# A change to a kernel

A Trainium2 kernel in Tile. Each change is traced through the code before it is run; then its result is given, and at the end why.

## The inputs

From the reference program:

~~~python
kernel_name = 'mk_conv_seq_d4_conv_nhwc256_5b2b37'
~~~

The reference program's inputs, by name, type and shape:

~~~text
x: float32 [4, 64, 256, 256]
L0_conv_z: float32 [1, 256, 33]
L0_conv_Xw1: float32 [33, 64]
L0_conv_Xb1: float32 [64]
L0_conv_Xw2: float32 [64, 64]
L0_conv_Xb2: float32 [64]
L0_conv_Xw3: float32 [64, 64]
L0_conv_Xb3: float32 [64]
L0_conv_Xwo: float32 [64, 64]
L0_conv_Xfreq: float32 [1, 64]
L0_conv_Yw1: float32 [33, 64]
L0_conv_Yb1: float32 [64]
L0_conv_Yw2: float32 [64, 64]
L0_conv_Yb2: float32 [64]
L0_conv_Yw3: float32 [64, 64]
L0_conv_Yb3: float32 [64]
L0_conv_Ywo: float32 [64, 64]
L0_conv_Yfreq: float32 [1, 64]
L0_conv_bias: float32 [64]
L1_conv_v: float32 [2, 1, 1, 256, 256]
L1_conv_conv_w: float32 [2, 64, 64]
L1_conv_tau: float32 [2, 1, 1, 256, 256]
L2_conv_z: float32 [1, 256, 33]
L2_conv_Xw1: float32 [33, 64]
L2_conv_Xb1: float32 [64]
L2_conv_Xw2: float32 [64, 64]
L2_conv_Xb2: float32 [64]
L2_conv_Xw3: float32 [64, 64]
L2_conv_Xb3: float32 [64]
L2_conv_Xwo: float32 [64, 64]
L2_conv_Xfreq: float32 [1, 64]
L2_conv_Yw1: float32 [33, 64]
L2_conv_Yb1: float32 [64]
L2_conv_Yw2: float32 [64, 64]
L2_conv_Yb2: float32 [64]
L2_conv_Yw3: float32 [64, 64]
L2_conv_Yb3: float32 [64]
L2_conv_Ywo: float32 [64, 64]
L2_conv_Yfreq: float32 [1, 64]
L2_conv_bias: float32 [64]
L3_conv_z: float32 [1, 256, 33]
L3_conv_Xw1: float32 [33, 64]
L3_conv_Xb1: float32 [64]
L3_conv_Xw2: float32 [64, 64]
L3_conv_Xb2: float32 [64]
L3_conv_Xw3: float32 [64, 64]
L3_conv_Xb3: float32 [64]
L3_conv_Xwo: float32 [64, 64]
L3_conv_Xfreq: float32 [1, 64]
L3_conv_Yw1: float32 [33, 64]
L3_conv_Yb1: float32 [64]
L3_conv_Yw2: float32 [64, 64]
L3_conv_Yb2: float32 [64]
L3_conv_Yw3: float32 [64, 64]
L3_conv_Yb3: float32 [64]
L3_conv_Ywo: float32 [64, 64]
L3_conv_Yfreq: float32 [1, 64]
L3_conv_bias: float32 [64]
~~~

## The kernel

This version passes the check below. Parts that the changes do not touch are left out, as marked.

~~~python
import math
from contextlib import ExitStack
import numpy as np
import concourse.bass as bass
import concourse.tile as tile
from concourse import mybir
from concourse._compat import with_exitstack
F32 = mybir.dt.float32
AF = mybir.ActivationFunctionType
ALU = mybir.AluOpType
PSUM = bass.MemoryType.PSUM
DRAM = bass.MemoryType.DRAM
P = 128
B, C, N = 4, 64, 256
ROW = 64
BLOCKS = N // ROW
HALF = N // 2
EMB, ORDER = 33, 64
CONV = ("L0_conv_", "L2_conv_", "L3_conv_")
NL = len(CONV)
PERIOD = N + ROW
ITEMS = 3
SPAN = ITEMS * PERIOD
REPEATS = 20
COPIES = 2 * REPEATS * ITEMS
FIRST = 4
GROUPS = 2
NB = B // GROUPS
CI = 4 // NB
M = CI * NB
ROUNDS = C // CI
HALVES = 2 * ROUNDS
STEPS = C
FULL = 2
A_PIECES = 2 * BLOCKS + 2
C_PIECES = 4 * BLOCKS + 2
AHEAD = 3
SHRINK = (1, 2, 3, 5, 6, 10, 11, 12, 14, 15)
W = 2 * N
PAIR = 2 * 2 * ROUNDS * NB * W + NB * W
IMAGES = (GROUPS, NB, ROUNDS, CI, BLOCKS, ROW, N)
TO_ROUNDS = (0, 2, 1, 5, 3, 4, 6)
INV_2PI = float(np.float32(1.0 / (2.0 * math.pi)))
ROUND = 12582912.0
C1 = 6.28125
C2 = float(np.float32(round((2.0 * math.pi - C1) * 2**21) / 2**21))
C3 = float(np.float32(2.0 * math.pi - C1 - C2))
PI = float(np.nextafter(np.float32(math.pi), np.float32(0.0)))
@with_exitstack
def conv_haar_kernel(
    ctx: ExitStack, tc: tile.TileContext, x, zT, w1, wbd, cols, wo, decay, wo_first, decay_first, bias, forward, inverse, wrow, pack, v, v_rows, out
):
    nc = tc.nc
    ctx.enter_context(tc.manual_schedule())
    const = ctx.enter_context(tc.tile_pool(name="const", bufs=1))
    dram = ctx.enter_context(tc.tile_pool(name="dram", bufs=1, space=DRAM))
    def coefficients(name):
        return dram.tile([CI, STEPS // 2, PAIR], F32, tag=name, name=name)
    coef = [coefficients(f"coef{g}") for g in range(GROUPS)]
    mixed = [coefficients(f"mixed{g}") for g in range(GROUPS)]
    unshrunk = coefficients("unshrunk")
    filt = [dram.tile([ROUNDS, 2, REPEATS, ITEMS, PERIOD], F32, tag=f"filt{l}", name=f"filt{l}") for l in range(NL)]
    def pool(name, bufs, stack=ctx, **kw):
        return stack.enter_context(tc.tile_pool(name=name, bufs=bufs, reuse_waits="tile", **kw))
    ac = pool("ac", 2)
    acps = pool("acps", 4, space=PSUM)
    def big(tag, name, bufs):
        return ac.tile([P, 2 * M, N], F32, tag=tag, name=name, bufs=bufs)
    def blocks(images):
        return images.rearrange("p (i k) j -> p i k j", i=2)
    rings = [acps]
    asked = [0]
    def banks(name):
        ring = rings[asked[0] % len(rings)]
        asked[0] += 1
        return [ring.tile([P, 2, N], F32, tag="ps", name=f"{name}_{r}") for r in range(2)]
    def load_x(t):
        grp, r = divmod(t, ROUNDS)
        xs = big("in", f"x_{t}", 3)
        n = CI if grp == 0 else 2 * M
        for k in range(0, 2 * M, n):
            nc.sync.dma_start(xs[:, k : k + n], x[grp, r, :, k : k + n])
        return xs
    def load_toeplitz(l, t):
        both = ac.tile([P, SPAN - ROW], F32, tag="toep", name=f"toep{l}_{t}", bufs=4)
        for r in range(2):
            start = filt[l].offset + (t % ROUNDS * 2 + r) * REPEATS * SPAN
            src = bass.AP(filt[l].tensor, start, [[SPAN - 4, 16], [SPAN - 1, 4], [1, SPAN - ROW]])
            nc.sync.dma_start(both[r * ROW : (r + 1) * ROW], src)
        return both
    early = ctx.enter_context(ExitStack())
    mp = early.enter_context(tc.tile_pool(name="mlp", bufs=1))
    mps = early.enter_context(tc.tile_pool(name="mlp_ps", bufs=2, space=PSUM))
    rings += [acps, pool("wide", 2, early, space=PSUM)]
    def constant(name, src, shape):
        t = mp.tile(shape, F32, tag=name, name=f"{name}_sb")
        nc.sync.dma_start(t, src)
        return t
    z_sb = constant("z", zT, [EMB, NL, N])
    w1_sb = constant("w1", w1, [EMB, NL, P])
    cols_sb = constant("cols", cols, [P, NL, 4])
    wbd_sb = [constant("wbd0", wbd[:, 0], [P, 2, P])]
# ... lines 103 to 106 left out
    def network(ls):
        n = len(ls)
        st = {}
        def part(name, width=N, bufs=1):
            return mp.tile([P, n, width], F32, tag=f"{name}{n}", name=f"{name}{ls[0]}", bufs=bufs)
        def product(d):
            ps = st["ps"] = mps.tile([P, n, N], F32, tag="ps", name=f"mlp_ps{ls[0]}{d}")
            for e, l in enumerate(ls):
                if d == 0:
                    nc.tensor.matmul(ps[:, e, :], w1_sb[:, l, :], z_sb[:, l, :], start=True, stop=True)
                else:
                    nc.tensor.matmul(ps[:, e, :], wbd_sb[l][:, d - 1, :], st["h"][:, e, :], start=True, stop=True)
        def shift(d):
            u, k, ps = part("u"), part("k"), st["ps"]
            for e, l in enumerate(ls):
                nc.vector.tensor_scalar(
                    u[:, e, :], ps[:, e, :], cols_sb[:, l, d : d + 1], cols_sb[:, l, 3:4], ALU.add, ALU.mult
                )
            st["u"], st["k"] = u, k
        def reduce(step):
            u, k = st["u"], st["k"]
            if step == 0:
                nc.vector.tensor_scalar(k, u, INV_2PI, ROUND, ALU.mult, ALU.add)
            elif step == 1:
                nc.vector.tensor_scalar(k, k, ROUND, None, ALU.subtract)
            elif step < 5:
                nc.vector.scalar_tensor_tensor(u, k, -(C1, C2, C3)[step - 2], u, ALU.mult, ALU.add)
            else:
                nc.vector.tensor_scalar(u, u, PI, -PI, ALU.min, ALU.max)
        def sine():
            st["h"] = part("h", bufs=2)
            nc.scalar.activation(st["h"], st["u"], AF.Sin)
        def repeated(r):
            ps = mps.tile([COPIES, N], F32, tag="ps", name=f"mlp_first{r}")
            nc.tensor.matmul(ps, wo_first_sb[:, r], st["h"][:, 0], start=True, stop=True)
            t = repeats[r]
            nc.vector.tensor_tensor(t[:, :N], ps, decay_first_sb[:, r], ALU.mult)
            nc.sync.dma_start(filt[0][r].rearrange("h c k e -> (h c k) e"), t)
        def last(e, k):
            l = ls[e]
            if k == 0:
                filters[l] = mp.tile([HALVES, ITEMS, PERIOD], F32, tag=f"padded{l}", name=f"padded{l}")
                nc.vector.memset(filters[l], 0.0)
            ps = st[l, k] = mps.tile([HALVES, N], F32, tag="ps", name=f"mlp_out{l}_{k}")
            nc.tensor.matmul(ps, wo_sb[:, l, k], st["h"][:, e, :], start=True, stop=True)
        def decayed(e, k):
            l = ls[e]
            nc.vector.tensor_tensor(filters[l][:, k, :N], st[l, k], decay_sb[:, k], ALU.mult)
        pieces = []
        for d in range(3):
            pieces += [lambda d=d: product(d), lambda d=d: shift(d), *(lambda k=k: reduce(k) for k in range(6)), sine]
        if ls == [0]:
            pieces += [lambda r=r: repeated(r) for r in range(2)]
            pieces += [lambda r=r: first_toep.append(load_toeplitz(0, r)) for r in range(2)]
            pieces += [lambda r=r: repeated(r) for r in range(2, FIRST)]
        ends = [(f, e, k) for e in range(n) for k in range(ITEMS) for f in (last, decayed)]
        return pieces + [lambda f=f, e=e, k=k: f(e, k) for f, e, k in ends]
    filters = {}
    first_toep = []
    repeats = [mp.tile([COPIES, PERIOD], F32, tag=f"first{r}", name=f"first{r}") for r in range(FIRST)]
    for t in repeats:
        nc.gpsimd.memset(t, 0.0)
    def spread(l, begin, end, parts):
        def put(copies):
            at = slice(2 * begin, 2 * end)
            src = filters[l][at].rearrange("p k e -> p (k e)").unsqueeze(1)
            to = filt[l].rearrange("t h c k e -> (t h) c (k e)")[at, copies]
            nc.sync.dma_start(to, src.to_broadcast([2 * (end - begin), copies.stop - copies.start, SPAN]))
        n = REPEATS // parts
        return [lambda c=c: put(slice(c * n, (c + 1) * n)) for c in range(parts)]
    first_x = [load_x(0)]
    forward_sb = const.tile([P, ROW], F32, tag="forward", name="forward_sb")
    nc.sync.dma_start(forward_sb, forward)
    inverse_sb = const.tile([P, ROW], F32, tag="inverse", name="inverse_sb")
    nc.sync.dma_start(inverse_sb, inverse)
    wrow_sb = const.tile([P, N], F32, tag="wrow", name="wrow_sb")
    nc.sync.dma_start(wrow_sb, wrow.partition_broadcast(P))
    bias_sb = const.tile([P, NL * C], F32, tag="bias", name="bias_sb")
    nc.sync.dma_start(bias_sb, bias.partition_broadcast(P))
    for p in network([0]):
        p()
    rest = []
    rest.append(lambda: wbd_sb.extend(constant(f"wbd{l}", wbd[:, l], [P, 2, P]) for l in (1, 2)))
    rest += network([1, 2])
    rest += spread(1, 0, ROUNDS, 10) + spread(2, 0, ROUNDS, 10)
    TILES = [(r, c) for r in range(2) for c in range(2)]
    def half(r):
        return slice(r * ROW, (r + 1) * ROW)
    def toeplitz(ps, data, t, j):
        for k in range(BLOCKS):
            for r, c in TILES:
                nc.tensor.matmul(
                    ps[r][half(c), j % 2, k * ROW :],
                    data[half(r), c, k, bass.ts(j, ROW)],
                    t(r, c)[:, : N - k * ROW],
                    start=k == 0,
                    stop=k == BLOCKS - 1,
                    tile_position=(r * ROW, c * ROW),
                )
    def haar(ps, pairs, matrix):
        for r, c in TILES:
            nc.tensor.matmul(
                ps[r][half(c)].rearrange("p h k -> p (h k)"),
                matrix[half(r)],
                pairs(r, c).rearrange("p h k -> p (h k)"),
                start=True,
                stop=True,
                tile_position=(r * ROW, c * ROW),
            )
    def filters_x(toep):
        return lambda r, c: toep[half(r), c * PERIOD : c * PERIOD + N]
    def filters_y(toep):
        return lambda r, c: toep[half(r), CI * PERIOD :]
    def forward_free(src, dst, name):
        cur, half = src, HALF
        whole = dst.rearrange("p n (k q) -> p n k q", k=BLOCKS)
        to = dst.rearrange("p n (k q) -> p (n k) q", k=BLOCKS)
        while half > 0:
            sums = nxt = None
            if half > 1:
                nxt = ac.tile([P, 2 * M, half], F32, tag=f"h{half}", name=f"{name}{half}", bufs=1)
# ... lines 228 to 244 left out
            half //= 2
    def diffs(src, half):
        if half < BLOCKS:
            return src.rearrange("p n (k q) -> p n k q", k=BLOCKS)[:, :, half : 2 * half, 0]
        m = half // BLOCKS
        return src.rearrange("p n (k q) -> p (n k) q", k=BLOCKS)[:, :, m : 2 * m]
    def scales(src):
        half = 2
        while half < N:
# ... lines 254 to 256 left out
    def inverse_free(src, dst, name, engine):
        blocks = src.rearrange("p n (k q) -> p n k q", k=BLOCKS)
        cur, half = blocks[:, :, 0:1, 0], 1
        while half < N:
            o = dst
            if half < HALF:
                o = ac.tile([P, 2 * M, 2 * half], F32, tag=f"h{2 * half}", name=f"{name}{2 * half}", bufs=1)
# ... lines 264 to 278 left out
    waiting = []
    def later(op):
        waiting.append(op)
    def flush():
        ops = list(waiting)
        waiting.clear()
        for op in ops:
            op()
    def run(ops, count):
        for _ in range(count):
            next(ops, None)
    def all_rows(grp_tile, r, images, joined):
        parts = images.rearrange("(m q) (h n) k -> q m h (n k)", q=2, h=2)
        n = NB * W
        pairs = []
        for q in range(2):
            for h in (slice(0, 2),) if joined else (slice(0, 1), slice(1, 2)):
                at = grp_tile.offset + ((h.start * 2 + q) * ROUNDS + r) * n
                rows = [[PAIR, P // 2], [2 * ROUNDS * n, h.stop - h.start], [1, n]]
                pairs.append((bass.AP(grp_tile.tensor, at, rows), parts[q][:, h]))
        return pairs
    def phase_a():
        total = GROUPS * ROUNDS
        st = [dict() for _ in range(total)]
        def filters(t):
            if t < total:
                st[t]["toep"] = first_toep[t] if t < len(first_toep) else load_toeplitz(0, t)
        def load(t):
            if t < total:
                st[t]["x"] = first_x[t] if t < len(first_x) else load_x(t)
        def rows(t, j):
            s = st[t]
            if j == 0:
                s["y"] = big("t0", f"ay_{t}", 2)
            if j % 2 == 0:
                s["ps"] = banks(f"a1ps{j}_{t}")
            toeplitz(s["ps"], blocks(s["x"]), filters_x(s["toep"]), j)
            if j % 2:
                for r, ps in enumerate(s["ps"]):
                    y = blocks(s["y"])[:, r, j - 1 : j + 1]
                    later(lambda y=y, ps=ps: nc.scalar.copy(y, ps))
        def columns(t, j):
            s = st[t]
            if j == 0:
                s["x1"] = big("m0", f"x1_{t}", 2)
            if j % 2 == 0:
                s["ps2"] = banks(f"a2ps{j}_{t}")
            toeplitz(s["ps2"], blocks(s["y"]), filters_y(s["toep"]), j)
            if j % 2:
                for e, ps in enumerate(s["ps2"]):
                    later(lambda e=e, ps=ps: residual(t, e, j, ps))
            if j == BLOCKS - 1:
                s["fw"] = big("m1", f"fw_{t}", 2)
                s["ops"] = forward_free(s["x1"], s["fw"], f"f{t}_")
        def residual(t, e, j, ps):
# ... lines 334 to 336 left out
            nc.vector.scalar_tensor_tensor(to, old, bias_sb[:, c : c + 1], ps, ALU.mult, ALU.add)
        def product(t, bp):
            s = st[t]
            if bp == 0:
                s["f"] = big("out", f"f_{t}", 2)
            two = banks(f"a3ps{bp}_{t}")
            fw = blocks(s["fw"])
            haar(two, lambda r, c: fw[half(r), c, 2 * bp : 2 * bp + 2], forward_sb)
            for b, ps in enumerate(two):
                f = s["f"][:, 4 * bp + 2 * b : 4 * bp + 2 * b + 2]
                w = wrow_sb.unsqueeze(1).to_broadcast([P, 2, N])
                later(lambda f=f, ps=ps, w=w: nc.vector.tensor_tensor(f, ps, w, ALU.mult))
        def store(t):
            for to, f in all_rows(coef[t // ROUNDS], t % ROUNDS, st[t]["f"], t >= ROUNDS):
                nc.sync.dma_start(to, f)
            st[t].clear()
        middle = BLOCKS + 2
        def piece(t, j):
            flush()
            if t == 0 and j == 0:
                filters(0)
                filters(1)
                load(0)
                load(1)
            if t == 0 and j < BLOCKS:
                copies[j]()
            if j == 2:
                filters(t + 2)
            if j < middle and 1 < t:
                run(st[t - 2]["ops"], 3 if j < BLOCKS else 2)
            if j < BLOCKS:
                if t < total:
                    rows(t, j)
            elif j < middle:
                if 2 < t:
                    product(t - 3, j - BLOCKS)
            elif 0 < t <= total:
                columns(t - 1, j - middle)
            if j == middle + 1 and t > 2:
                store(t - 3)
            if j == A_PIECES - 1:
                load(t + 2)
        copies = spread(0, FIRST, ROUNDS, BLOCKS)
        pieces = [lambda t=t, j=j: piece(t, j) for t in range(total) for j in range(A_PIECES)]
        last = [lambda: [piece(total, j) for j in range(BLOCKS + 1)]]
        last += [lambda j=j: piece(total, j) for j in range(BLOCKS + 1, A_PIECES)]
        last += [lambda bp=bp: (flush(), product(total - 2, bp)) for bp in range(2)]
        t = total - 1
        end = [lambda: (flush(), run(st[t]["ops"], 16), store(t - 1))]
        end += [lambda bp=bp: (flush(), product(t, bp)) for bp in range(2)]
        end.append(lambda: (flush(), store(t)))
        return pieces, last, end
    def phase_b(grp):
        units = 2 * STEPS
        mixers = []
        def raw(u):
            return grp == GROUPS - 1 and u % 2 == 1 and FULL <= u // 2 < STEPS
        st = [dict() for _ in range(STEPS)]
        un = [dict() for _ in range(units)]
        pieces = []
        def step_of(ap, s, images):
            n = NB * W
            at = ap.offset + s // 2 * PAIR + s % 2 * P // CI * n
            rows = bass.AP(ap.tensor, at, [[n, P // CI], [STEPS // 2 * PAIR, CI], [1, n]])
            return rows, images.rearrange("p b w -> p (b w)")
        def load_f(s):
            if s >= STEPS:
                return
            d = st[s]
            d["f"] = bp.tile([P, NB, W], F32, tag="ft", name=f"ft_{grp}_{s}", bufs=4)
            rows, f = step_of(coef[grp], s, d["f"])
            nc.sync.dma_start(f, rows)
        def load_v(s):
# ... lines 410 to 413 left out
            def fetch(first, count, tag):
                n = 2 * count * W
                t = bp.tile([P, count, 2, W], F32, tag=tag, name=f"{tag}_{grp}_{first}_{s}", bufs=3)
                at = v.offset + s * P * 4 * W + first * 2 * W
                nc.sync.dma_start(t.rearrange("p i k w -> p (i k w)"), bass.AP(v.tensor, at, [[4 * W, P], [1, n]]))
                d["v"] += [t[:, i, 0] for i in range(count)]
                d["tau"] += [t[:, i, 1] for i in range(count)]
            fetch(0, 2 if grp < GROUPS - 1 else 1, "v")
            if grp == GROUPS - 1 and not raw(2 * s + 1):
                fetch(1, 1, "raw")
        def four(name, at, b):
            tiles = [st[s][name] for s in range(2)]
            tiles.append(bp.tile([P, NB, W], F32, tag="m", name=f"spare_{name}_{grp}_{b}", bufs=3))
            return [t[at, b, bass.ts(h, N)] for t in tiles for h in range(2)]
        def join(image):
            a, b, c, d, t, u = four("f", half(image), image)
            op = nc.vector.tensor_tensor
            op(t, a, b, ALU.add)
            op(b, a, b, ALU.subtract)
            op(u, c, d, ALU.add)
# ... lines 434 to 438 left out
        def part():
# ... lines 440 to 447 left out
            op(d, b, d, ALU.subtract)
            op(b, t, u, ALU.subtract)
        def mix(u):
            s, i = divmod(u, 2)
            un[u]["f4"] = bps.tile([P, NB, W], F32, tag="f4", name=f"f4_{grp}_{u}", bufs=1)
            for b in range(NB):
                for r in range(2):
                    q = r ^ b
                    nc.tensor.matmul(
                        un[u]["f4"][half(q), b, :],
                        mixers[0][half(r), bass.ts(i, C)],
                        st[s]["f"][half(r), b],
                        start=True,
                        stop=True,
                        tile_position=(r * ROW, q * ROW),
                    )
        def both(u, name):
            return st[u // 2][name][u % 2].unsqueeze(1).to_broadcast([P, NB, W])
        def multiply(u):
            if raw(u):
                t = st[u // 2]["raw"] = bp.tile([P, NB, W], F32, tag="raw", name=f"raw_{grp}_{u}", bufs=3)
                nc.vector.tensor_copy(t, un[u]["f4"])
                return
            un[u]["x"] = bp.tile([P, NB, W], F32, tag="x", name=f"x_{grp}_{u}", bufs=2)
            nc.vector.tensor_tensor(un[u]["x"], un[u]["f4"], both(u, "v"), ALU.mult)
        def sign(u):
            if raw(u):
                return
            un[u]["m"] = bp.tile([P, NB, W], F32, tag="m", name=f"m_{grp}_{u}", bufs=3)
            nc.scalar.activation(un[u]["m"], un[u]["x"], AF.Sign)
        def magnitude(u):
            if raw(u):
                return
            un[u]["a"] = bps.tile([P, NB, W], F32, tag="a", name=f"a_{grp}_{u}", bufs=1)
            nc.scalar.activation(un[u]["a"], un[u]["x"], AF.Abs)
        def less(u):
            if raw(u):
                return
            nc.vector.tensor_tensor(un[u]["a"], un[u]["a"], both(u, "tau"), ALU.subtract)
        def threshold(u):
            if raw(u):
                return
            nc.vector.scalar_tensor_tensor(un[u]["m"], un[u]["a"], 0.0, un[u]["m"], ALU.max, ALU.mult)
        def exchange(s):
            st[s]["other"] = bp.tile([P, W], F32, tag="other", name=f"other_{grp}_{s}", bufs=2)
            for q in range(2):
                nc.scalar.copy(st[s]["other"][half(q)], st[s]["f"][half(1 - q), 1])
        def add(u):
            s, i = divmod(u, 2)
            if raw(u):
                un[u].clear()
                return
            m = un[u]["m"]
            if i:
                nc.gpsimd.tensor_tensor(st[s]["g"], st[s]["g"], m, ALU.add)
            else:
                g = st[s]["g"] = bp.tile([P, NB, W], F32, tag="gt", name=f"gt_{grp}_{s}", bufs=3)
                nc.gpsimd.tensor_tensor(g[:, 0], m[:, 0], st[s]["f"][:, 0], ALU.add)
                nc.gpsimd.tensor_tensor(g[:, 1], m[:, 1], st[s]["other"], ALU.add)
            un[u].clear()
        def store(s):
            to, g = step_of(mixed[grp], s, st[s]["g"])
            nc.sync.dma_start(to, g)
            st[s].clear()
        def store_raw(s):
            if s < FULL:
                t = st[s]["raw"] = bp.tile([P, NB, W], F32, tag="raw", name=f"none_{grp}_{s}", bufs=3)
                nc.gpsimd.memset(t, 0.0)
            to, g = step_of(unshrunk, s, st[s]["raw"])
            nc.sync.dma_start(to, g)
        def piece(u, j):
            s, i = divmod(u, 2)
            if j == 0:
                if u < units:
                    multiply(u)
                if 0 < u <= units:
                    less(u - 1)
                if 1 < u <= units + 1:
                    add(u - 2)
                if i == 0 and s == 3:
                    part()
                    store(0)
                    store(1)
                if i == 0 and s > 3 and not raw(2 * s - 3):
                    store(s - 2)
                if i and raw(2 * s - 1):
                    store(s - 1)
            elif j == 1:
                if u + 1 < units:
                    mix(u + 1)
                if u < units:
                    sign(u)
                if i and s < STEPS and grp == GROUPS - 1:
                    store_raw(s)
                if 0 < u <= units:
                    threshold(u - 1)
                if i == 0 and s > 0:
                    load_v(s + 2)
                    load_f(s + 3)
            else:
                if u < units:
                    magnitude(u)
                if i == 0 and s < STEPS:
                    exchange(s)
        def start():
            mixers.append(bp.tile([P, P], F32, tag="mix", name=f"mix_{grp}", bufs=1))
            nc.sync.dma_start(mixers[0], pack)
            for s in range(4):
                load_f(s)
            for s in range(3):
                load_v(s)
        pieces += [start] + [lambda: None] * 10 + [lambda: [join(b) for b in range(NB)], lambda: mix(0)]
        for u in range(units + 2):
            for j in range(3):
                pieces.append(lambda u=u, j=j: piece(u, j))
        pieces.append(lambda: piece(units + 2, 0))
        return pieces
    def phase_c():
        total = GROUPS * ROUNDS
        alone = total - ROUNDS
        st = [dict() for _ in range(total)]
        def load(t):
            if t >= total:
                return
            st[t]["g"] = big("in", f"g_{t}", 3)
            st[t]["scales"] = scales(st[t]["g"])
            for rows, g in all_rows(mixed[t // ROUNDS], t % ROUNDS, st[t]["g"], False):
                nc.sync.dma_start(g, rows)
        def load_raw(t):
            if alone <= t < total:
                r = st[t]["raw"] = late["sb"].tile([P, 2 * M, N], F32, tag="raw", name=f"raw_{t}", bufs=2)
                for rows, to in all_rows(unshrunk, t % ROUNDS, r, False):
                    nc.sync.dma_start(to, rows)
        def load_rows():
            late["rows"] = late["sb"].tile([P, 2, 2, W], F32, tag="rows", name="rows")
# ... lines 583 to 588 left out
        def shrink(t, k):
# ... lines 590 to 592 left out
            def split(name, h):
                return s[name].rearrange("p (s b h) k -> p s b (h k)", s=2, b=NB)[:, h]
            def rows(k, h):
                return late["rows"][:, k, h].unsqueeze(1).to_broadcast([P, NB, W])
            h, op = divmod(SHRINK.index(k), 5) if k in SHRINK else (0, -1)
            if op == 0:
                if h == 0:
                    s["shrunk"] = late["sb"].tile([P, 2 * M, N], F32, tag="shrunk", name=f"shrunk_{t}", bufs=2)
                s["x"] = late["ps"].tile([P, NB, W], F32, tag="x", name=f"x_{t}_{h}")
# ... lines 602 to 611 left out
        def scaled(t, count):
            if count and 1 < t < total:
                run(st[t]["scales"], count)
        def filters(t, l):
            if t < total:
                st[t]["toep", l] = load_toeplitz(l, t)
# ... lines 618 to 626 left out
        def step(t, count):
            if t < total:
                run(st[t]["ops"], count)
        def product(t, h):
            if t >= total:
                return
            s = st[t]
            if h == 0:
                s["y"] = big("m1", f"z_{t}", 2)
            two = banks(f"c0ps{h}_{t}")
            ci = s["ci"].rearrange("p (s b h) k -> p s b h k", s=2, b=2)
            haar(two, lambda r, c: ci[half(r), h, c], inverse_sb)
            for e, ps in enumerate(two):
                z = blocks(s["y"])[:, e, 2 * h : 2 * h + 2]
                copy = nc.vector.tensor_copy if e and t >= alone else nc.scalar.copy
                later(lambda z=z, ps=ps, copy=copy: copy(z, ps))
        def rows(t, l, j):
            s = st[t]
            if j == 0:
                s["half", l] = big("t0", f"ch{l}_{t}", 2)
            if j % 2 == 0:
                s["ps", l] = banks(f"c{l}r{j}_{t}")
            toeplitz(s["ps", l], blocks(s["y"]), filters_x(s["toep", l]), j)
            if j % 2:
                for r, ps in enumerate(s["ps", l]):
                    y = blocks(s["half", l])[:, r, j - 1 : j + 1]
                    later(lambda y=y, ps=ps: nc.scalar.copy(y, ps))
        def columns(t, l, j):
            s = st[t]
            if j == 0:
                s["new"] = big("out", f"o_{t}", 2) if l == 2 else big("m0", f"cy_{t}", 2)
            if j % 2 == 0:
                s["ps", l] = banks(f"c{l}c{j}_{t}")
            toeplitz(s["ps", l], blocks(s["half", l]), filters_y(s["toep", l]), j)
            if j % 2:
                new, old = blocks(s["new"]), blocks(s["y"])
                for e, ps in enumerate(s["ps", l]):
                    later(lambda e=e, ps=ps: residual(t, l, e, j, new, old, ps))
            if j == BLOCKS - 1:
                s["y"] = s["new"]
        def residual(t, l, e, j, new, old, ps):
# ... lines 668 to 670 left out
            if l == 2 and t == total - 1:
                nc.sync.dma_start(blocks(out[t // ROUNDS, t % ROUNDS])[:, e, j - 1 : j + 1], to)
        def store(t):
            if t < total - 1:
                n = 2 * CI if t < alone else CI
                for k in range(0, 2 * M, n):
                    nc.sync.dma_start(out[t // ROUNDS, t % ROUNDS][:, k : k + n], st[t]["y"][:, k : k + n])
            st[t].clear()
        R1, C2, R2, C1 = 0, BLOCKS + 1, 2 * BLOCKS + 1, 3 * BLOCKS + 2
        def piece(t, j):
            flush()
            if j == 0:
                if t == 0:
                    load(2)
                sums(t + 2)
            if j == (BLOCKS if t == 0 else 1):
                load(t + 3)
            if j == 2:
                filters(t + 1, 1)
            if j == C2 + BLOCKS + 1 and t > 1:
                store(t - 2)
            if j == R2 + BLOCKS:
                filters(t, 2)
            first = t == alone - AHEAD
            if t >= alone - AHEAD:
                if j == 0 and first:
                    load_raw(alone)
                    load_rows()
                if j == 2 and first:
                    scale_rows()
                if j == BLOCKS + 1:
                    load_raw(t + AHEAD + 1)
                shrink(t + AHEAD, j - 2 * first)
            if R1 <= j < R1 + BLOCKS:
                if t < total:
                    rows(t, 1, j - R1)
            elif C2 <= j < C2 + BLOCKS:
                if 1 < t:
                    columns(t - 2, 2, j - C2)
            elif R2 <= j < R2 + BLOCKS:
                if 0 < t <= total:
                    rows(t - 1, 2, j - R2)
            elif j >= C1:
                if t < total:
                    columns(t, 1, j - C1)
            else:
                product(t + 1, int(j > BLOCKS))
            if t == 0:
                scaled(3, 2 * (2 * BLOCKS <= j < C1))
                scaled(2, int(j > 0))
            else:
                scaled(t + 3, {8: 3, 9: 2, 15: 1, 16: 1}.get(j, 0))
            if j > 0:
                step(t + 2, 1)
        def start():
            load(0)
            load(1)
            filters(0, 1)
            sums(0)
            sums(1)
        before = [start] + [lambda t=t: step(t, 4) for t in range(2) for _ in range(4)]
        haar_first = [lambda h=h: (flush(), product(0, h)) for h in range(2)]
        pieces = [lambda t=t, j=j: piece(t, j) for t in range(total + 2) for j in range(C_PIECES)]
        pieces.append(lambda: (flush(), store(total - 1)))
        return before, haar_first, pieces
    def beside(main, side, lead, tail, weights=(1,)):
        weights = [weights[k % len(weights)] for k in range(len(main))]
        all_of = sum(weights[lead : len(main) - tail])
        done = 0
        for k, p in enumerate(main):
            p()
            want = len(side) * sum(weights[lead : k + 1]) // max(1, all_of)
            for q in side[done:want]:
                q()
            done = max(done, want)
    late = {}
    (a, a_last, a_end), (c_before, c_first, c) = phase_a(), phase_c()
    cut_a, cut_c = (ROUNDS + 2) * A_PIECES + BLOCKS + 4, (ROUNDS - AHEAD) * C_PIECES
    beside(a[:cut_a], rest, 2, 3 * A_PIECES)
    early.close()
    rings[:] = [acps]
    during = ctx.enter_context(ExitStack())
    bp = pool("b", 2, during)
    bps = pool("bps", 2, during, space=PSUM)
    beside(a[cut_a : -2 * A_PIECES], phase_b(0), 2, 0)
    a, head = a[-2 * A_PIECES :], A_PIECES + BLOCKS
    beside(a[:head], c_before[:1], A_PIECES - 1, 0)
    beside(a[head:], c_before[1:5], 0, 2)
    beside(a_last, c_before[5:], 0, 5)
    during.close()
    bp = pool("b2", 2, during)
    bps = pool("bps2", 2, during, space=PSUM)
    mid = 3 * BLOCKS + 2
    main = c_first + a_end[:1] + c[:BLOCKS] + c[mid:C_PIECES] + a_end[1:] + c[BLOCKS:mid] + c[C_PIECES:cut_c]
    beside(main, phase_b(1), len(c_first) + len(a_end) + 2 * BLOCKS, 0)
    during.close()
    rings[:] = [acps, acps, pool("wide2", 2, space=PSUM)]
    late["sb"] = pool("late", 1)
    late["ps"] = pool("late_ps", 1, space=PSUM)
    beside(c[cut_c:], [], 0, 0)
def _haar(n):
    m = np.eye(n)
# ... lines 773 to 780 left out
    at = np.zeros((BLOCKS, ROW), np.int64)
    for k in range(BLOCKS):
        at[k, 0] = k
# ... lines 784 to 787 left out
def _decay():
    t = np.linspace(0.0, 1.0, N, dtype=np.float32)[None, :]
    deltas = np.linspace(math.log(0.01) / 1.5, math.log(0.01) / 0.3, C, dtype=np.float32)[:, None]
    d = np.exp(-t * np.abs(deltas)).astype(np.float32)
    return np.concatenate([d, d / np.float32(2 * N)], axis=0)
def _blocks(a, b):
    m = np.zeros((2 * ORDER, 2 * ORDER), np.float32)
    m[:ORDER, :ORDER] = a
    m[ORDER:, ORDER:] = b
    return m
def kernel(**inputs):
# ... lines 799 to 807 left out
    def by_block(name):
        return ordered(name)[1].reshape(BLOCKS, ROW, N).transpose(1, 0, 2).reshape(ROW, BLOCKS * N)
    def by_row(name):
        m = ordered(name)
        m = m.reshape(2, 2, 2, ROW // 2, 2, N).transpose(3, 1, 4, 0, 2, 5)
        return m.reshape(STEPS, 2, 2, W)
    signs = np.sign(full)[order][:ROW, :ROW]
    signs[0] = 1.0
    scaled = signs * w[order][:ROW, None] / math.sqrt(N)
    signs = signs * w[order][:ROW, None]
    pack = a["L1_conv_conv_w"].transpose(2, 0, 1).reshape(C, P)
    v = np.stack([by_row("v"), by_row("tau")], axis=3)
    filters = [[[r * CI, r * CI + 1, C + r * CI + h] for h in range(2)] for r in range(ROUNDS)]
    filters = np.array(filters).reshape(HALVES, ITEMS)
    first = np.repeat(filters.reshape(ROUNDS, 2, 1, ITEMS)[:FIRST], REPEATS, axis=2).reshape(FIRST, COPIES)
    wo = [_blocks(a[p + "Xwo"], a[p + "Ywo"]) for p in CONV]
    arrays = {
        "x": f(a["x"].reshape(IMAGES).transpose(TO_ROUNDS).reshape(GROUPS, ROUNDS, P, CI * BLOCKS, N)),
        "zT": f(np.stack([a[p + "z"].reshape(N, EMB).T for p in CONV], axis=1)),
        "w1": f(np.stack([np.concatenate([a[p + "Xw1"], a[p + "Yw1"]], axis=1) for p in CONV], axis=1)),
        "wbd": f(
            np.stack(
                [np.stack([_blocks(a[p + "X" + w], a[p + "Y" + w]) for w in ("w2", "w3")], axis=1) for p in CONV],
                axis=1,
            )
        ),
        "cols": f(
            np.stack(
# ... lines 836 to 841 left out
                ],
                axis=1,
            )
        ),
        "wo": f(np.stack([w[:, filters.T] for w in wo], axis=1)),
        "decay": f(_decay()[filters]),
        "wo_first": f(np.stack([wo[0][:, c] for c in first], axis=1)),
        "decay_first": f(np.stack([_decay()[c] for c in first], axis=1)),
        "bias": f(np.concatenate([a[p + "bias"] for p in CONV])),
        "forward": f(np.concatenate([signs.T, signs.T[:, np.arange(ROW) ^ 1]]).astype(np.float32)),
        "inverse": f(np.concatenate([scaled] * 2).astype(np.float32)),
        "wrow": f(w[order].astype(np.float32)),
        "pack": f(np.concatenate([pack, pack])),
        "v": f(np.repeat(v[:, :, None], C, axis=2)),
        "v_rows": f(np.stack([by_block("v"), by_block("tau")], axis=1)),
    }
    nc = bacc.Bacc("TRN2", target_bir_lowering=False, num_devices=1)
    args = [
        nc.dram_tensor(f"in_{n}", m.shape, mybir.dt.from_np(m.dtype), kind="ExternalInput").ap()
        for n, m in arrays.items()
    ]
    args.append(nc.dram_tensor("out", arrays["x"].shape, F32, kind="ExternalOutput").ap())
# ... lines 864 to 869 left out
~~~

## The check

Each version is built for the chip and then run in the instruction-level simulator with its race detector on. The run must end, and the outputs must be finite and agree with the reference within bounds. A version can fail by a data race, a semaphore race, a deadlock, NaN or inf, wrong values, a read of memory that it has not written, or a refusal by the build. The simulator fills memory that was never written with NaN and refuses most reads of bytes that still belong to an earlier tile. Tile gives a tile its slot at its first write; tiles of one tag take their slots in the order in which the code first writes them, while other ready work may be reordered; a deadlock over slots is found when the kernel is built.

## Change 1, to the kernel above

~~~diff
--- before.py
+++ after.py
@@ -48,7 +48,7 @@
 PI = float(np.nextafter(np.float32(math.pi), np.float32(0.0)))
 @with_exitstack
 def conv_haar_kernel(
-    ctx: ExitStack, tc: tile.TileContext, x, zT, w1, wbd, cols, wo, decay, wo_first, decay_first, bias, forward, inverse, wrow, pack, v, v_rows, out
+    ctx: ExitStack, tc: tile.TileContext, x, zT, w1, wbd, cols, wo, decay, wo_first, decay_first, bias, bias_pairs, forward, folds, inverse, wrow, pack, v, v_rows, out
 ):
     nc = tc.nc
     ctx.enter_context(tc.manual_schedule())
@@ -77,7 +77,7 @@
     def load_x(t):
         grp, r = divmod(t, ROUNDS)
         xs = big("in", f"x_{t}", 3)
-        n = CI if grp == 0 else 2 * M
+        n = CI if grp == 0 else M
         for k in range(0, 2 * M, n):
             nc.sync.dma_start(xs[:, k : k + n], x[grp, r, :, k : k + n])
         return xs
@@ -88,6 +88,15 @@
             src = bass.AP(filt[l].tensor, start, [[SPAN - 4, 16], [SPAN - 1, 4], [1, SPAN - ROW]])
             nc.sync.dma_start(both[r * ROW : (r + 1) * ROW], src)
         return both
+    def load_hankel(t):
+        rows = ac.tile([P, SPAN - ROW], F32, tag="toep", name=f"hankel_{t}", bufs=4)
+        for r in range(2):
+            start = filt[0].offset + (t % ROUNDS * 2 + r) * REPEATS * SPAN + PERIOD - ROW + 1
+            src = bass.AP(filt[0].tensor, start, [[SPAN + 4, 16], [SPAN + 1, 4], [1, PERIOD + N]])
+            nc.sync.dma_start(rows[half(r), : PERIOD + N], src)
+        return rows
+    middle = ctx.enter_context(ExitStack())
+    fp = pool("fold", 1, middle)
     early = ctx.enter_context(ExitStack())
     mp = early.enter_context(tc.tile_pool(name="mlp", bufs=1))
     mps = early.enter_context(tc.tile_pool(name="mlp_ps", bufs=2, space=PSUM))
@@ -183,9 +192,14 @@
     nc.sync.dma_start(wrow_sb, wrow.partition_broadcast(P))
     bias_sb = const.tile([P, NL * C], F32, tag="bias", name="bias_sb")
     nc.sync.dma_start(bias_sb, bias.partition_broadcast(P))
+    folds_sb = fp.tile([P, 2, 2, ROW], F32, tag="folds", name="folds_sb")
+    pairs_sb = fp.tile([P, ROUNDS], F32, tag="pairs", name="pairs_sb")
     for p in network([0]):
         p()
-    rest = []
+    def load_folds():
+        nc.sync.dma_start(folds_sb, folds)
+        nc.sync.dma_start(pairs_sb, bias_pairs)
+    rest = [load_folds]
     rest.append(lambda: wbd_sb.extend(constant(f"wbd{l}", wbd[:, l], [P, 2, P]) for l in (1, 2)))
     rest += network([1, 2])
     rest += spread(1, 0, ROUNDS, 10) + spread(2, 0, ROUNDS, 10)
@@ -203,10 +217,10 @@
                     stop=k == BLOCKS - 1,
                     tile_position=(r * ROW, c * ROW),
                 )
-    def haar(ps, pairs, matrix):
+    def haar(ps, pairs, matrix, crossed=False):
         for r, c in TILES:
             nc.tensor.matmul(
-                ps[r][half(c)].rearrange("p h k -> p (h k)"),
+                ps[r ^ c if crossed else r][half(c)].rearrange("p h k -> p (h k)"),
                 matrix[half(r)],
                 pairs(r, c).rearrange("p h k -> p (h k)"),
                 start=True,
@@ -214,7 +228,7 @@
                 tile_position=(r * ROW, c * ROW),
             )
     def filters_x(toep):
-        return lambda r, c: toep[half(r), c * PERIOD : c * PERIOD + N]
+        return lambda r, c: toep[half(r), (r == c) * PERIOD : (r == c) * PERIOD + N]
     def filters_y(toep):
         return lambda r, c: toep[half(r), CI * PERIOD :]
     def forward_free(src, dst, name):
@@ -300,9 +314,14 @@
     def phase_a():
         total = GROUPS * ROUNDS
         st = [dict() for _ in range(total)]
+        def folded(t):
+            return ROUNDS <= t < total
         def filters(t):
             if t < total:
-                st[t]["toep"] = first_toep[t] if t < len(first_toep) else load_toeplitz(0, t)
+                if folded(t):
+                    st[t]["hankel"] = load_hankel(t)
+                else:
+                    st[t]["toep"] = first_toep[t] if t < len(first_toep) else load_toeplitz(0, t)
         def load(t):
             if t < total:
                 st[t]["x"] = first_x[t] if t < len(first_x) else load_x(t)
@@ -312,12 +331,98 @@
                 s["y"] = big("t0", f"ay_{t}", 2)
             if j % 2 == 0:
                 s["ps"] = banks(f"a1ps{j}_{t}")
-            toeplitz(s["ps"], blocks(s["x"]), filters_x(s["toep"]), j)
+            x_of = (lambda r, c: s["fold"][half(r), c]) if folded(t) else filters_x(s["toep"])
+            toeplitz(s["ps"], blocks(s["x"]), x_of, j)
             if j % 2:
                 for r, ps in enumerate(s["ps"]):
                     y = blocks(s["y"])[:, r, j - 1 : j + 1]
                     later(lambda y=y, ps=ps: nc.scalar.copy(y, ps))
+            if j % 2 and folded(t):
+                plain(t, j)
+        def fold(t):
+            s = st[t]
+            s["fold"] = fp.tile([P, 3, N], F32, tag="fold", name=f"fold_{t}", bufs=3)
+            two = banks(f"foldps_{t}")
+            for k in range(BLOCKS):
+                for i in range(2):
+                    for r, c in TILES:
+                        if i and r != c:
+                            continue
+                        nc.tensor.matmul(
+                            two[i][half(c), 0 if i else r, bass.ts(k, ROW)],
+                            s["hankel"][half(r), i * PERIOD + k * ROW : i * PERIOD + (k + 1) * ROW],
+                            folds_sb[half(r), 0, 0 if i else c],
+                            start=True,
+                            stop=True,
+                            tile_position=(r * ROW, c * ROW),
+                        )
+            s["bias"] = fp.tile([P, ROW], F32, tag="bh", name=f"bh_{t}", bufs=3)
+            at = t % ROUNDS
+            def evacuate():
+                nc.scalar.copy(s["fold"][:, :2], two[0])
+                nc.vector.tensor_copy(s["fold"][:, 2], two[1][:, 0])
+                nc.vector.tensor_scalar(s["bias"], folds_sb[:, 1, 0], pairs_sb[:, at : at + 1], None, ALU.mult)
+            later(evacuate)
+        def plain(t, j):
+            s = st[t]
+            if j == 1:
+                s["u"] = big("t1" if t < ROUNDS + 2 else "m1", f"u_{t}", 2)
+            two = banks(f"u{j}ps_{t}")
+            data = blocks(s["x"])
+            for i in range(2):
+                for k in range(BLOCKS):
+                    for r, c in TILES:
+                        nc.tensor.matmul(
+                            two[r][half(c), i, bass.ts(k, ROW)],
+                            data[half(r), c, k, bass.ts(j - 1 + i, ROW)],
+                            folds_sb[half(r), 1, r],
+                            start=True,
+                            stop=True,
+                            tile_position=(r * ROW, c * ROW),
+                        )
+            for r, ps in enumerate(two):
+                u = blocks(s["u"])[:, r, j - 1 : j + 1]
+                later(lambda u=u, ps=ps: nc.scalar.copy(u, ps))
+        def both_axes(t, j):
+            s = st[t]
+            if j == 0:
+                s["f"] = big("out", f"f_{t}", 2)
+            if j % 2 == 0:
+                s["ps2"] = banks(f"a2ps{j}_{t}")
+            for name in ("y", "u"):
+                data = blocks(s[name])
+                for k in range(BLOCKS):
+                    for r, c in TILES:
+                        q = r ^ c
+                        whole = name == "y"
+                        nc.tensor.matmul(
+                            s["ps2"][c][half(q), j % 2, k * ROW : N if whole else (k + 1) * ROW],
+                            data[half(r), c, k, bass.ts(j, ROW)],
+                            s["fold"][half(r), 2, : N - k * ROW] if whole else s["bias"][half(r)],
+                            start=whole and k == 0,
+                            stop=not whole and k == BLOCKS - 1,
+                            tile_position=(r * ROW, q * ROW),
+                        )
+            if j % 2:
+                for b, ps in enumerate(s["ps2"]):
+                    f = s["f"][:, 2 * (j - 1) + 2 * b : 2 * (j - 1) + 2 * b + 2]
+                    copy = nc.vector.tensor_copy if b else nc.scalar.copy
+                    later(lambda f=f, ps=ps, copy=copy: copy(f, ps))
+        def join_blocks(t):
+            f = st[t]["f"].rearrange("p n (k q) -> p n k q", k=BLOCKS)[:, :, :, 0]
+            tmp = fp.tile([P, 2 * M, BLOCKS], F32, tag="jt", name=f"jt_{t}", bufs=1)
+            pair = f.rearrange("p n (t q) -> p n t q", q=2)
+            even, odd = pair[:, :, :, 0], pair[:, :, :, 1]
+            op = nc.gpsimd.tensor_tensor
+            op(tmp[:, :, 0:2], even, odd, ALU.add)
+            op(tmp[:, :, 2:4], even, odd, ALU.subtract)
+            nc.gpsimd.tensor_scalar(f[:, :, 2:4], tmp[:, :, 2:4], math.sqrt(2.0), None, ALU.mult)
+            op(f[:, :, 0], tmp[:, :, 0], tmp[:, :, 1], ALU.add)
+            op(f[:, :, 1], tmp[:, :, 0], tmp[:, :, 1], ALU.subtract)
         def columns(t, j):
+            if folded(t):
+                both_axes(t, j)
+                return
             s = st[t]
             if j == 0:
                 s["x1"] = big("m0", f"x1_{t}", 2)
@@ -350,7 +455,7 @@
             for to, f in all_rows(coef[t // ROUNDS], t % ROUNDS, st[t]["f"], t >= ROUNDS):
                 nc.sync.dma_start(to, f)
             st[t].clear()
-        middle = BLOCKS + 2
+        half_way = BLOCKS + 2
         def piece(t, j):
             flush()
             if t == 0 and j == 0:
@@ -362,33 +467,35 @@
                 copies[j]()
             if j == 2:
                 filters(t + 2)
-            if j < middle and 1 < t:
+            if j < half_way and 1 < t <= ROUNDS + 1:
                 run(st[t - 2]["ops"], 3 if j < BLOCKS else 2)
+            if j == 1 and folded(t - 2):
+                join_blocks(t - 2)
+            if j == 3 and folded(t - 2):
+                store(t - 2)
             if j < BLOCKS:
                 if t < total:
                     rows(t, j)
-            elif j < middle:
-                if 2 < t:
+            elif j < half_way:
+                if 2 < t <= ROUNDS + 2:
                     product(t - 3, j - BLOCKS)
+                if j == BLOCKS + 1 and folded(t + 1):
+                    fold(t + 1)
             elif 0 < t <= total:
-                columns(t - 1, j - middle)
-            if j == middle + 1 and t > 2:
+                columns(t - 1, j - half_way)
+            if j == half_way + 1 and 2 < t <= ROUNDS + 2:
                 store(t - 3)
             if j == A_PIECES - 1:
                 load(t + 2)
         copies = spread(0, FIRST, ROUNDS, BLOCKS)
         pieces = [lambda t=t, j=j: piece(t, j) for t in range(total) for j in range(A_PIECES)]
-        last = [lambda: [piece(total, j) for j in range(BLOCKS + 1)]]
-        last += [lambda j=j: piece(total, j) for j in range(BLOCKS + 1, A_PIECES)]
-        last += [lambda bp=bp: (flush(), product(total - 2, bp)) for bp in range(2)]
-        t = total - 1
-        end = [lambda: (flush(), run(st[t]["ops"], 16), store(t - 1))]
-        end += [lambda bp=bp: (flush(), product(t, bp)) for bp in range(2)]
-        end.append(lambda: (flush(), store(t)))
-        return pieces, last, end
+        last = [lambda: [piece(total, j) for j in range(half_way)]]
+        last += [lambda j=j: piece(total, j) for j in range(half_way, A_PIECES)]
+        last.append(lambda: (flush(), join_blocks(total - 1), store(total - 1)))
+        return pieces, last
     def phase_b(grp):
         units = 2 * STEPS
-        mixers = []
+        mixers, xs = [], []
         def raw(u):
             return grp == GROUPS - 1 and u % 2 == 1 and FULL <= u // 2 < STEPS
         st = [dict() for _ in range(STEPS)]
@@ -418,8 +525,8 @@
                 nc.sync.dma_start(t.rearrange("p i k w -> p (i k w)"), bass.AP(v.tensor, at, [[4 * W, P], [1, n]]))
                 d["v"] += [t[:, i, 0] for i in range(count)]
                 d["tau"] += [t[:, i, 1] for i in range(count)]
-            fetch(0, 2 if grp < GROUPS - 1 else 1, "v")
-            if grp == GROUPS - 1 and not raw(2 * s + 1):
+            fetch(0, 1, "v")
+            if not raw(2 * s + 1):
                 fetch(1, 1, "raw")
         def four(name, at, b):
             tiles = [st[s][name] for s in range(2)]
@@ -455,7 +562,7 @@
                     q = r ^ b
                     nc.tensor.matmul(
                         un[u]["f4"][half(q), b, :],
-                        mixers[0][half(r), bass.ts(i, C)],
+                        mixers[0][half(r), b * grp, bass.ts(i, C)],
                         st[s]["f"][half(r), b],
                         start=True,
                         stop=True,
@@ -468,7 +575,10 @@
                 t = st[u // 2]["raw"] = bp.tile([P, NB, W], F32, tag="raw", name=f"raw_{grp}_{u}", bufs=3)
                 nc.vector.tensor_copy(t, un[u]["f4"])
                 return
-            un[u]["x"] = bp.tile([P, NB, W], F32, tag="x", name=f"x_{grp}_{u}", bufs=2)
+            if grp == 0:
+                un[u]["x"] = xs[0][:, u % 2]
+            else:
+                un[u]["x"] = bp.tile([P, NB, W], F32, tag="x", name=f"x_{grp}_{u}", bufs=2)
             nc.vector.tensor_tensor(un[u]["x"], un[u]["f4"], both(u, "v"), ALU.mult)
         def sign(u):
             if raw(u):
@@ -550,8 +660,10 @@
                 if i == 0 and s < STEPS:
                     exchange(s)
         def start():
-            mixers.append(bp.tile([P, P], F32, tag="mix", name=f"mix_{grp}", bufs=1))
-            nc.sync.dma_start(mixers[0], pack)
+            mixers.append(bp.tile([P, 1 + grp, P], F32, tag="mix", name=f"mix_{grp}", bufs=1))
+            nc.sync.dma_start(mixers[0], pack[:, : 1 + grp])
+            if grp == 0:
+                xs.append(big("m0", "products", 2).rearrange("p (u b h) k -> p u b (h k)", u=2, b=NB))
             for s in range(4):
                 load_f(s)
             for s in range(3):
@@ -635,7 +747,7 @@
                 s["y"] = big("m1", f"z_{t}", 2)
             two = banks(f"c0ps{h}_{t}")
             ci = s["ci"].rearrange("p (s b h) k -> p s b h k", s=2, b=2)
-            haar(two, lambda r, c: ci[half(r), h, c], inverse_sb)
+            haar(two, lambda r, c: ci[half(r), h, c], inverse_sb, t >= alone)
             for e, ps in enumerate(two):
                 z = blocks(s["y"])[:, e, 2 * h : 2 * h + 2]
                 copy = nc.vector.tensor_copy if e and t >= alone else nc.scalar.copy
@@ -744,7 +856,7 @@
                 q()
             done = max(done, want)
     late = {}
-    (a, a_last, a_end), (c_before, c_first, c) = phase_a(), phase_c()
+    (a, a_last), (c_before, c_first, c) = phase_a(), phase_c()
     cut_a, cut_c = (ROUNDS + 2) * A_PIECES + BLOCKS + 4, (ROUNDS - AHEAD) * C_PIECES
     beside(a[:cut_a], rest, 2, 3 * A_PIECES)
     early.close()
@@ -758,11 +870,12 @@
     beside(a[head:], c_before[1:5], 0, 2)
     beside(a_last, c_before[5:], 0, 5)
     during.close()
+    middle.close()
     bp = pool("b2", 2, during)
     bps = pool("bps2", 2, during, space=PSUM)
     mid = 3 * BLOCKS + 2
-    main = c_first + a_end[:1] + c[:BLOCKS] + c[mid:C_PIECES] + a_end[1:] + c[BLOCKS:mid] + c[C_PIECES:cut_c]
-    beside(main, phase_b(1), len(c_first) + len(a_end) + 2 * BLOCKS, 0)
+    main = c_first + c[:BLOCKS] + c[mid:C_PIECES] + c[BLOCKS:mid] + c[C_PIECES:cut_c]
+    beside(main, phase_b(1), len(c_first) + 2 * BLOCKS, 0)
     during.close()
     rings[:] = [acps, acps, pool("wide2", 2, space=PSUM)]
     late["sb"] = pool("late", 1)
@@ -815,14 +928,22 @@
     signs[0] = 1.0
     scaled = signs * w[order][:ROW, None] / math.sqrt(N)
     signs = signs * w[order][:ROW, None]
-    pack = a["L1_conv_conv_w"].transpose(2, 0, 1).reshape(C, P)
+    pack = a["L1_conv_conv_w"].transpose(2, 0, 1)
+    swap = np.arange(C) ^ 1
+    pack = np.stack([pack, pack[swap][:, :, swap]], axis=1).reshape(C, 2, P)
+    x = a["x"].reshape(IMAGES).transpose(TO_ROUNDS)
+    x = x.reshape(GROUPS, -1, ROW, CI * BLOCKS * BLOCKS, ROW)
+    x = np.stack([x[0], x[1][:, ::-1, :, ::-1]])
+    fold = np.stack([signs.T, signs.T[:, np.arange(ROW) ^ 1]], axis=1)
+    fold = np.stack([fold, fold[::-1]], axis=1).astype(np.float32)
+    bias = a["L0_conv_bias"].reshape(ROUNDS, CI).T
     v = np.stack([by_row("v"), by_row("tau")], axis=3)
-    filters = [[[r * CI, r * CI + 1, C + r * CI + h] for h in range(2)] for r in range(ROUNDS)]
+    filters = [[[r * CI + 1 - h, r * CI + h, C + r * CI + h] for h in range(2)] for r in range(ROUNDS)]
     filters = np.array(filters).reshape(HALVES, ITEMS)
     first = np.repeat(filters.reshape(ROUNDS, 2, 1, ITEMS)[:FIRST], REPEATS, axis=2).reshape(FIRST, COPIES)
     wo = [_blocks(a[p + "Xwo"], a[p + "Ywo"]) for p in CONV]
     arrays = {
-        "x": f(a["x"].reshape(IMAGES).transpose(TO_ROUNDS).reshape(GROUPS, ROUNDS, P, CI * BLOCKS, N)),
+        "x": f(x.reshape(GROUPS, ROUNDS, P, CI * BLOCKS, N)),
         "zT": f(np.stack([a[p + "z"].reshape(N, EMB).T for p in CONV], axis=1)),
         "w1": f(np.stack([np.concatenate([a[p + "Xw1"], a[p + "Yw1"]], axis=1) for p in CONV], axis=1)),
         "wbd": f(
@@ -848,7 +969,9 @@
         "wo_first": f(np.stack([wo[0][:, c] for c in first], axis=1)),
         "decay_first": f(np.stack([_decay()[c] for c in first], axis=1)),
         "bias": f(np.concatenate([a[p + "bias"] for p in CONV])),
+        "bias_pairs": f(np.repeat(bias, ROW, axis=0)),
         "forward": f(np.concatenate([signs.T, signs.T[:, np.arange(ROW) ^ 1]]).astype(np.float32)),
+        "folds": f(np.concatenate([fold, fold])),
         "inverse": f(np.concatenate([scaled] * 2).astype(np.float32)),
         "wrow": f(w[order].astype(np.float32)),
         "pack": f(np.concatenate([pack, pack])),
~~~

### Trace

1. Hunks in order.
- Signature gains `bias_pairs`, `folds`; `load_x` group 1 uses `n = M` = 4.
- `load_hankel`: tag "toep", reads `filt[0]`.
- SBUF pool "fold" (`fp`) on new stack `middle`, holding `folds_sb`, `pairs_sb`; `load_folds` heads `rest`.
- `haar` gains `crossed`; `filters_x` picks the item by `r == c`.
- Phase A, t = 32..63: `fold`, `plain`, `both_axes`, `join_blocks`; tags "fold", "bh", "jt", "t1", "m1", "out", PSUM "ps".
- `piece` guards change; `a_end` goes.
- Phase B: `fetch` split into "v" and "raw"; mixer [P, 1+grp, P]; group 0 `x` is a view of one "m0" tile.
- Phase C: crossed inverse for t ≥ 32; `middle.close()`.
- Host: `pack` stacked, `x[1]` reversed, `filters` reordered.
Constants: NB=2, CI=2, M=4, ROUNDS=32, PERIOD=320, SPAN=960, cut_a = 34·10+8 = 348.

2. Does `load_hankel` stay inside its half? Half size 20·960 = 19200. Start 320−64+1 = 257; largest offset 257 + 15·964 + 3·961 + 575 = 18175 < 19200, so in bounds.
Row shift: modulo SPAN, outer step 964 is +4 and inner step 961 is +1, so (a, b) has shift 4a+b. The address rises monotonically in the pair, and partition p = 4a+b starts at 257+p. `load_toeplitz` uses the same 16×4 split with −4 and −1. `fold` reads columns up to 320+256 = 576, exactly the written width.

3. Hankel values. Row p, column m is at 257+p+m. For i=0 that is item 1 at index p+m−63; negative indices land in item 0's zero padding (256..319). For i=1 it is item 2 at the same index. Thus H[p,m] = f[m−(63−p)].
The matmul contracts p: out[m,q] = Σ_p f[64k+m−63+p]·folds[p,0,c,q], on partitions half(c). With `folds[:,0]` not reversed, row m holds the reversed Toeplitz row times the Haar signs. The data rows must then be reversed, and the host reverses `x[1]` on both ROW axes. The residual matrix `folds[:,1]` is `fold[::-1]`, also reversed. The reversals agree.

4. `filters_x` against the new `filters`. Items for half h are [ch 1−h, ch h, Y h]. For r == c, item 1 is channel r = c. For r ≠ c, item 0 is channel 1−r = c. Unfolded rounds therefore still get channel c. In `fold`, item 1 on half r is channel r, written to `two[0][half(c), r]`; `rows` reads `s["fold"][half(r), c]`, channel c. Item 2 goes to `two[1][half(r), 0]` for r == c, filling both halves.

5. PSUM in `fold`. Each `two[i]` is [P,2,256] fp32, 2 KiB per partition, one bank. For i=0, TILES gives (0,0), (0,1), (1,0), (1,1), with output `two[i][half(c), 0 if i else r, bass.ts(k, ROW)]` and `tile_position=(r * ROW, c * ROW)`.
- (0,0) writes `two[0]`, partitions 0..63, columns 0..63, from row tile 0.
- (1,0) writes `two[0]`, partitions 0..63, columns 256..319, from row tile 64.
- (0,1) and (1,1) share partitions 64..127 of that bank in the same way.
Do different row tiles write one bank and quadrant together? The Trainium skill (PSUM — Partial Sum Buffer) states that two TensorE writes from different row tiles of one tiling mode into one bank × quadrant raise the collision error at 4 or more fp32 columns; each matmul here writes 64. The Trainium skill (TensorE: Matmul & The Clock Gate) states that tiled matmuls on different row groups start about 4 ns apart and overlap. Between (0,0) and (1,0) stands only (0,1). Two TensorE instructions get queue order only, and the printed code has no semaphore or manual edge between them. Different columns do not separate them. This is a bank conflict, first at `fold(32)` in piece (31, 5), index 315, and in every later round.

6. The other new matmuls, by the same test.
- `fold` i=1: row 0 writes half 0 and row 64 writes half 1 of `two[1]`, different quadrants.
- `plain`: `two[r][half(c)]`, bank by row tile. Every start=True is a single matmul, so clearing bits harms no data.
- `both_axes`: `ps2[c][half(r ^ c)]`. Bank 0 gets r=0 on half 0 and r=1 on half 1; bank 1 the reverse. Quadrants are disjoint, the pattern `mix` gives with `q = r ^ b`.
- Crossed `haar`: `ps[r ^ c][half(c)]`; bank 0 takes (0,0) on half 0 and (1,1) on half 1, again disjoint.
Only `fold` at i=0 puts two row tiles on one bank × quadrant.

7. Accumulation in `both_axes`. At j even, "y" k=0 starts on columns 0..255 and sets their bits; the later "y" and "u" matmuls add. At j odd, start clears bits but not data, after the j-even group is complete. The sums are right.

8. Readers in `evacuate`. ScalarE reads `two[0]` whole, both slots written over k = 0..3. VectorE reads only `two[1][:, 0]`, which is written. `folds_sb` and `pairs_sb` are loaded by `rest[0]` early in `beside`, long before piece 315. `s["hankel"]` for t=32 loads at piece (30, 2). `join_blocks` uses GpSimd on SBUF only, after the flush of the j=3 copies.

9. Slots.
- "m1": `fw_31` is written from piece (33, 0) and read by `product(31)` at t=34, j=4,5. `u_34` is first written at (34, 2), and `fw_30` was released at (33, 5): two slots suffice.
- "out": `f_32` is written at (33, 8), `f_30` stored at (33, 7); `f_31` is written at (34, 5), after `store(32)` at (34, 3). `f_33` is written at (34, 8), after `store(31)` at (34, 7).
- "m0": "products" is first written after piece 348, when `x1_31` is finished.
- "raw" in group 0: one tile per step, three steps ahead with 3 slots, like "v".
- Of the users of "t1", `inverse_free` and `sums` lie in left-out lines, as do `forward_free`, `join`, `part`, `load_v` and `shrink`; these are not traced.

10. Space per partition. `fp` adds 1024 + 128 + 3·3072 + 3·256 + 128 ≈ 11 KiB. Pool "b" has "v" at 3·4 KiB plus "raw" at 3·4 KiB, equal to the old 3·8 KiB, and loses "x" at 8 KiB. "t1" may be touched earlier, beside "mlp". Left-out lines prevent a total. `middle` closes after `early` and `during`, in stack order. PSUM counts are unchanged.

11. Weighing. Indices, written bytes, flags and printed slot counts close. The bank conflict of step 5 follows from printed lines and recurs in all 32 folded rounds, first at piece (31, 5). A space refusal would come earlier, at build, but it is only possible and cannot be summed. Wrong values from the channel swap would show only at the end. The forecast is a failure by the PSUM bank conflict in `fold`, counted as a data race.

Verdict before the run: it fails with a data race (chance of passing: 14 in 100).

### Result

The version failed with a data race.

~~~text
PsumBankConflict: PSUM bank conflict (core 0): PE WRITE(foldps_32_0_6399) and the earlier PE WRITE(foldps_32_0_6399) both use PSUM bank 6, partitions 0-31, and nothing orders them: the earlier instruction is PE instruction #4223 and engine PE is only synchronized with PE instructions through #4212. PSUM collision: two Tensor Engine matmuls from different row tiles (stationary operands at SBUF partitions 0 and 64, tiling mode 64x64) write the same PSUM bank quadrant (partitions 0-63 and 0-63) without ordering. The PE array runs different row tiles of one tiling mode concurrently; on trn2 this is NRT error 1004 (PSUM_COLLISION) at 4 or more fp32 columns per matmul and silently wrong sums at 1-2 columns.
Prior Instruction I-6401 :  PE Matmult wait:S[Activation_49]>=133 out=[dt.float32@foldps_32_0_6399_set:[[512, 64], [1, 64]]] in=[dt.float32@folds_sb_125_set:[[256, 64], [1, 64]], dt.float32@hankel_32_6130_set:[[896, 64], [1, 64]]] start_tensor_calc=True stop_tensor_calc=True tile_size=(64, 64) tile_position=(0, 0) 
Current Instruction I-6403 :  PE Matmult wait:S[DMAHW5_49]>=688 out=[dt.float32@foldps_32_0_6399_set+256:[[512, 64], [1, 64]]] in=[dt.float32@folds_sb_125_set+16384:[[256, 64], [1, 64]], dt.float32@hankel_32_6130_set+57344:[[896, 64], [1, 64]]] start_tensor_calc=True stop_tensor_calc=True tile_size=(64, 64) tile_position=(64, 0) 
~~~

## Trying a fix

Step 5 found it: `foldps_32_0` is `two[0]`, PSUM bank 6; the matmuls at `tile_position` (0, 0) and (64, 0) write partitions 0-63, 256 columns apart, unordered. Choosing the bank by `r` separates row tiles. Step 6's test clears the other printed matmuls.

~~~diff
--- before.py
+++ after.py
@@ -350,5 +350,5 @@
                             continue
                         nc.tensor.matmul(
-                            two[i][half(c), 0 if i else r, bass.ts(k, ROW)],
+                            two[r][half(c), i, bass.ts(k, ROW)],
                             s["hankel"][half(r), i * PERIOD + k * ROW : i * PERIOD + (k + 1) * ROW],
                             folds_sb[half(r), 0, 0 if i else c],
@@ -360,6 +360,8 @@
             at = t % ROUNDS
             def evacuate():
-                nc.scalar.copy(s["fold"][:, :2], two[0])
-                nc.vector.tensor_copy(s["fold"][:, 2], two[1][:, 0])
+                nc.scalar.copy(s["fold"][:, 0], two[0][:, 0])
+                nc.vector.tensor_copy(s["fold"][:, 1], two[1][:, 0])
+                nc.scalar.copy(s["fold"][half(0), 2], two[0][half(0), 1])
+                nc.vector.tensor_copy(s["fold"][half(1), 2], two[1][half(1), 1])
                 nc.vector.tensor_scalar(s["bias"], folds_sb[:, 1, 0], pairs_sb[:, at : at + 1], None, ALU.mult)
             later(evacuate)
~~~

Each bank now has one row tile. Slot 0 of `two[r]` holds channel r on both halves; slot 1 holds item 2 on half r alone, and `evacuate` copies only that half, so no unwritten bytes are read. Tile counts and space stay unchanged. The run stopped at `fold(32)`, so a later fault, such as wrong values from the channel swap, could still show, but the traced indices agree and a pass is expected. Chance of passing: 83 in 100.

The patched version passed the check.

The patched version passed, which confirms that the bank choice in `fold` was the fault; it was not run on a chip. The patch cures it: the bank now follows the row tile, with no added wait. Nothing of the change is given up, though `evacuate` takes four PSUM copies instead of two. The two hunks depend on each other, so neither was tested alone. The printed lines show no second place to mend.

## Why change 1 failed

The deciding rule comes from the Trainium skill (PSUM — Partial Sum Buffer): two row tiles of one tiling mode must not write one bank × quadrant unsynchronized, and disjoint columns do not help. Before the change `toeplitz` and `haar` kept to it through `ps[r]`, one bank per row tile.

A chip would be harmed too: each of these matmuls writes 64 fp32 columns, and the message gives error 1004 from 4 columns up.

The trace in hindsight. Step 5 decided it, down to the round and the pair of matmuls.

In step 2, "rises monotonically in the pair" holds in a and in b, each alone, but not along p: (0, 3) starts at 3140 and (1, 0) at 1221. The bound stands, since it takes both maxima.

In step 9, "three steps ahead with 3 slots" fits only `start`, which fetches three steps; after it `load_v(s + 2)` runs two ahead. The slot count still holds, since `less` has read the oldest tile by then.

The runs settle step 10: the build found space. The passing run also bears out the channel order of steps 3 and 4; the failing run stopped before its outputs were compared.

To carry over. When a change adds or re-indexes tiled matmuls, list for each PSUM bank and partition range the row tiles that write it. Two row tiles of one tiling mode on one bank × quadrant can collide even at disjoint columns if nothing orders them, so either the bank or the quadrant changes with the row index of `tile_position`, or a wait or an explicit drain between the two matmuls lets the earlier one complete.
